# A change to a kernel

A Trainium2 kernel in raw Bass. Each change is traced through the code before it is run; then its result is given, and at the end why.

## The inputs

From the reference program:

~~~python
kernel_name = 'mk_early_fusion_d1_tok_img1024_r4_e2f5bb'
~~~

The reference program's inputs, by name, type and shape:

~~~text
x: float32 [64, 3, 128, 128]
txt: float32 [64, 77, 256]
L0_tok_pixel_masks: float32 [4, 1, 168, 168]
L0_tok_conv_w: float32 [256, 3, 14, 14]
L0_tok_class_emb: float32 [256]
L0_tok_la_ln_q_g: float32 [256]
L0_tok_la_ln_q_b: float32 [256]
L0_tok_la_wq: float32 [256, 256]
L0_tok_la_ln_kv_g: float32 [256]
L0_tok_la_ln_kv_b: float32 [256]
L0_tok_la_wkv: float32 [256, 512]
L0_tok_la_proj_w: float32 [256, 256]
L0_tok_la_proj_b: float32 [256]
L0_tok_ga_ln_q_g: float32 [256]
L0_tok_ga_ln_q_b: float32 [256]
L0_tok_ga_wq: float32 [256, 256]
L0_tok_ga_ln_kv_g: float32 [256]
L0_tok_ga_ln_kv_b: float32 [256]
L0_tok_ga_wkv: float32 [256, 512]
L0_tok_ga_proj_w: float32 [256, 256]
L0_tok_ga_proj_b: float32 [256]
L0_tok_mod_w: float32 [256, 256]
L0_tok_mod_b: float32 [256]
L0_attn_w_qkv: float32 [768, 256]
L0_attn_w_proj: float32 [256, 256]
L0_attn_b_proj: float32 [256]
L0_attn_q_gamma: float32 [16]
L0_attn_q_beta: float32 [16]
L0_attn_k_gamma: float32 [16]
L0_attn_k_beta: float32 [16]
L0_ffn_W_lin: float32 [256, 256]
L0_ffn_b_lin: float32 [256]
L0_ffn_gate_w: float32 [8, 256]
L0_ffn_left: float32 [8, 256, 4]
L0_ffn_right: float32 [8, 4, 256]
~~~

## The kernel

This version passes the check below. Parts that the changes do not touch are left out, as marked.

~~~python
import numpy as np
import concourse.bass as bass
import concourse.mybir as mybir
from contextlib import ExitStack
F32 = mybir.dt.float32
F32R = mybir.dt.float32r
BF16 = mybir.dt.bfloat16
ALU = mybir.AluOpType
ACT = mybir.ActivationFunctionType
AX_X = mybir.AxisListType.X
P = 128
C = 256
CC = C // P
IMAGES = 64
# ... lines 15 to 17 left out
CELLS = GRID * GRID
TXT = 77
SEQ = WINDOWS + 1 + TXT
# ... lines 21 to 24 left out
STEP_B = 13
STEP_W = STEP_B * WINDOWS
STEPS = -(-IMAGES // STEP_B)
# ... lines 28 to 30 left out
HEADS, HD = 16, 16
GB = 4
GROUPS = IMAGES // GB
GT = GB * SEQ
TILES = 3
TP = GT // TILES
QUADS = HEADS // 4
ROW = 32
SP = SEQ + 1
EXPERTS, RANK = 8, 4
LR = EXPERTS * RANK
FFN_N = C + LR + EXPERTS
ROWS = ['la_proj_b', 'class_emb', 'ga_ln_q_g', 'ga_ln_q_b', 'ga_proj_b', 'mod_b', 'b_proj', 'b_lin']
TOKEN_ROWS = 6
COLS = ['la_ln_q_g', 'la_ln_kv_g', 'ga_ln_kv_g', 'la_ln_q_b', 'la_ln_kv_b', 'ga_ln_kv_b', 'mod_b', 'class_emb', 'ga_proj_b']
# ... lines 46 to 53 left out
class Split:
    def __init__(self, hi, lo):
        self.hi, self.lo = hi, lo
    def chunks(self, pick, n=CC):
        return Split([pick(self.hi, c) for c in range(n)], [pick(self.lo, c) for c in range(n)])
class Constants:
    def __init__(self, nc, ctx):
        def sb(name, shape, dt=F32):
            return ctx.enter_context(nc.sbuf_tensor(name, shape, dt))
# ... lines 63 to 68 left out
        self.right = sb("right", [TILES * LR + 1, TILES, C])
# ... lines 70 to 72 left out
        self.w_mean = sb("w_mean", [P, CC, 2 * HEADS])
        self.rope_in = sb("rope_in", [TP, TILES, 2, HD])
        self.rope_g = sb("rope_g", [TP, 8, HD])
        self.rope_s = sb("rope_s", [TP, TILES, 2, HD])
        self.tabs = sb("tabs", [TP, 3, TILES, 2, HD])
        self.earlier = sb("earlier", [TP, EXPERTS, EXPERTS])
        self.pick_row = sb("pick_row", [P, QUADS, SEQ], BF16)
        self.patT = sb("patT", [P, CC, ALL_W])
        self.clsT = sb("clsT", [P, CC, IMAGES])
        self.eps5 = sb("eps5", [P, 1])
        names = "w_mm w_sub w_ok w_high w_low rope_in tab_ok zeroed filled dve_1 act_1 pool_1"
# ... lines 84 to 90 stand in the diff
        self.raw = [raw[:, :, 0:2 * C], raw[:, :, 2 * C:3 * C]]
        self.uncentred = self.raw + [self.w_f[:]]
    def load_tables(self, nc, sp, io):
        sp.dma_start(self.b_proj[:], io['rows'][TOKEN_ROWS].unsqueeze(0).broadcast_to([P, C])
                     ).then_inc(self.S['rope_in'], 16)
        sp.dma_start(self.rope_in[:], io['rope']).then_inc(self.S['rope_in'], 16)
        sp.dma_start(self.rope_g[:], io['rope_g'].unsqueeze(0).broadcast_to([TP, 8, HD])).then_inc(self.S['rope_in'], 16)
    LOADS = 3 + 1 + TILES + 1
    def load_weights(self, nc, sp, io):
        sources = (io['w_qkv'][:, 0:2 * C], io['w_qkv'][:, 2 * C:3 * C], io['w_ffn'], io['w_proj'])
# ... lines 101 to 103 left out
        for t in range(TILES):
            sp.dma_start(self.right[LR * t:LR * (t + 1), t], io['right']).then_inc(self.w_in, 16)
        sp.dma_start(self.right[TILES * LR:TILES * LR + 1], io['rows'][TOKEN_ROWS + 1:TOKEN_ROWS + 2].unsqueeze(1).broadcast_to(
            [1, TILES, C])).then_inc(self.w_in, 16)
    def fill_early(self, nc, pool, link):
# ... lines 109 to 114 left out
        nc.gpsimd.memset(self.right[:], 0.0).then_inc(self.S['zeroed'], 1)
# ... lines 116 to 149 left out
    def high(self, nc, act, n):
# ... lines 151 to 154 left out
        nc.scalar.copy(w.hi[:].bitcast(F32R), raw).then_inc(self.S['w_high'], 1)
# ... lines 156 to 169 left out
def table(text):
    return [(name, int(k), int(time)) for name, k, time in (step.split('.') for step in text.split())]
# ... lines 172 to 183 left out
def wait(engine, semaphore, n):
    if n > 0:
        engine.wait_ge(semaphore, n)
# ... lines 187 to 205 left out
X_SLOTS, XS_SLOTS, PE_SLOTS, XT_SLOTS, KV_SLOTS = 3, 3, 4, 3, 6
GV = C + LH
def patch_tokens(nc, io, consts, h_dram, sem):
    with ExitStack() as ctx:
        def sb(name, shape, dt=F32):
            return ctx.enter_context(nc.sbuf_tensor(name, shape, dt))
# ... lines 212 to 217 left out
        w_proj, w_gproj, w_mod = (sb(n, [P, CC, C]) for n in ("w_proj", "w_gproj", "w_mod"))
        w_g = sb("w_g", [P, CC, GV])
        rows = sb("rows", [P, TOKEN_ROWS, C])
        cols = sb("cols", [P, len(COLS), CC])
# ... lines 222 to 226 left out
        lnv, rstd = sb("lnv", [P, 2, CELLS]), sb("rstd", [P, 2, CELLS])
# ... lines 228 to 232 left out
        agg, agg_2, aggT = sb("agg", [P, C]), sb("agg_2", [P, C]), sb("aggT", [P, CC, STEP_W])
# ... lines 234 to 236 left out
        gv, gw = sb("gv", [P, GV]), sb("gw", [P, C])
# ... lines 238 to 242 left out
        xT = Split(sb("pT_hi", [P, XT_SLOTS, CC, STEP_W]), sb("pT_lo", [P, XT_SLOTS, CC, STEP_W]))
# ... lines 244 to 258 left out
        p_T = ctx.enter_context(nc.psum_tensor("p_T", [P, 4, P], F32))
        p_mm = ctx.enter_context(nc.psum_tensor("p_mm", [P, 2 * C], F32))
# ... lines 261 to 265 left out
        S = {**{n: sem(n) for n in names}, **consts.loads}
        x_in = [S[f"x_in{n}"] for n in range(X_SLOTS)]
        st_rows = [S[f"st_rows{n}"] for n in range(2)]
        st_txt = S['st_txt']
        PREPARED = 3
        CENTRE_PE, CENTRE_DVE = (3, 5, 6), (3, 4, 6)
# ... lines 272 to 280 left out
        def sync(sp):
# ... lines 282 to 284 left out
            def step(name, s, k):
                M, half = WIN[s], s % 2
                if name == 'x':
# ... lines 288 to 290 left out
                    if s == 0 and k == 0:
                        weight(w_conv_raw, 'conv_w', 'wc_in')
                        sp.dma_start(cols[:], io['cols']).then_inc(S['cols_in'], 16)
# ... lines 294 to 314 left out
                if name == 'rows':
                    sp.wait_ge(S['patch'], s + 1)
                    sp.dma_start(h_rows[STEP_B * s:STEP_B * s + M // WINDOWS, 0:WINDOWS], patch[0:M, half]).then_inc(st_rows[half], 16)
                if name == 'cls':
                    sp.wait_ge(S['cls_ok'], s + 1)
                    sp.dma_start(h_rows[STEP_B * s:STEP_B * s + M // WINDOWS, WINDOWS], cls_out[0:M // WINDOWS, half]
                                 ).then_inc(st_rows[half], 16)
            return step
        def gpsimd(pool, link, clear):
# ... lines 324 to 333 left out
            def step(name, s, k):
# ... lines 335 to 355 left out
                if name == 'vw':
# ... lines 357 to 364 left out
                    if s == STEPS - 1 and k == 0:
                        pool.wait_ge(S['conv'], CELLS * STEPS)
                        pool.wait_ge(S['kv_mm'], CELLS * STEPS)
                        pool.wait_ge(S['stat'], CELLS * STEPS)
                        pool.wait_ge(S['red'], (CELLS - 1) * STEPS)
                        clear()
            return step
        def scalar(act, link):
# ... lines 373 to 384 left out
            nc.scalar.copy(w_conv.hi[:].bitcast(F32R), w_conv_raw).then_inc(S['w_hi'], 1)
            def step(name, s, k):
                M, half, n = WIN[s], s % 2, CELLS * s + k
                nb = M // WINDOWS
                if name == 'xhi':
# ... lines 390 to 394 left out
                    nc.scalar.copy(xs.hi[:, n % XS_SLOTS, :, 0:M].bitcast(F32R), raw).then_inc(S['xs_hi'], 1)
# ... lines 396 to 469 left out
        def vector(dve, link):
# ... lines 471 to 514 left out
            def step(name, s, k):
                M, half, n = WIN[s], s % 2, CELLS * s + k
                nb = M // WINDOWS
                if name == 'stats':
# ... lines 519 to 529 left out
                    if k == 0:
                        wait(dve, S['rstd'], s - 1)
                    moments(pe[0:M, n % PE_SLOTS], stats[0:M, half, k], mv[0:M, half, k], 'stat')
                if name == 'xlo':
                    dve.wait_ge(S['xT_out'], n + 1)
                    nc.vector.tensor_tensor(xT.lo[:, n % XT_SLOTS, :, 0:M].bitcast(F32R), p_xT[:, n % 2, 0:CC, 0:M],
                                            xT.hi[:, n % XT_SLOTS, :, 0:M], ALU.subtract).then_inc(S['xT_lo'], 1)
# ... lines 537 to 551 left out
                if name == 'prod':
                    dve.wait_ge(S['q_ok'], s + 1)
                    dve.wait_ge(S['kv_out'], CELLS * s + LOAD_CELLS * (k + 1))
                    part = kv[0:M, ring(s, k), :, 0:C]
# ... lines 556 to 561 left out
                if name == 's_max':
                    shape = [M, CELLS, LH]
                    dve.wait_ge(S['score'], PIECES * (s + 1))
                    dve.wait_ge(S['rstd'], s + 1)
# ... lines 566 to 573 left out
                if name == 'att':
# ... lines 575 to 580 left out
                    nc.vector.tensor_tensor(a, a, rstd[0:M, half].unsqueeze(2).broadcast_to(shape), ALU.mult).then_inc(S['att'], 1)
# ... lines 582 to 590 left out
                        nc.vector.tensor_tensor(agg[0:M], agg[0:M], agg_2[0:M], ALU.add).then_inc(S['agg'], 1)
# ... lines 592 to 608 left out
                if name == 'patch':
                    dve.wait_ge(S['mod'], s + 1)
                    wait(dve, st_rows[half], 32 * (s // 2))
# ... lines 612 to 639 left out
                if name == 'cls':
                    dve.wait_ge(S['cl'], s + 1)
                    wait(dve, st_rows[half], 32 * (s // 2))
# ... lines 643 to 649 left out
        def tensor(pe_, freed):
            def use(bank, semaphore, n):
                take(pe_, freed, (bank,), semaphore, n)
            def mm(out, lhs, rhs):
                for c, (a, b) in enumerate(zip(lhs, rhs)):
                    mm_ = nc.tensor.matmul(out, a, b, start=(c == 0), stop=(c == len(lhs) - 1))
                return mm_
            def mm_split(out, lhs, rhs):
                parts = [(lhs.hi, rhs.hi), (lhs.hi, rhs.lo), (lhs.lo, rhs.hi)]
                return mm(out, [x.bitcast(F32R) for a, _ in parts for x in a], [x.bitcast(F32R) for _, b in parts for x in b])
            def transpose(out, x, M):
                for c in range(CC):
                    mm_ = nc.tensor.transpose(out[:, c, 0:M], x[:, c * P:(c + 1) * P], ident[0:M, 0:M])
                return mm_
            def chunks(w):
                return [w[:, c] for c in range(CC)]
            def bias_and_mean(n, bias, mean, w):
                pe_.wait_ge(S['wide'], (1, 0, 2).index(n) + 1)
                mm(bias, chunks(beta_wide[:, n]), chunks(w))
                mm(mean, chunks(gamma_wide[:, n]), chunks(w)).then_inc(S['b_mm'], 1)
# ... lines 670 to 678 left out
            def prepare_class(part):
# ... lines 680 to 683 left out
                if part == 1:
# ... lines 685 to 687 left out
                    mm(p_mm[:, 0:C], chunks(cls_T), chunks(w_gq)).then_inc(S['cls_pe'], 1)
                if part == 2:
# ... lines 690 to 692 left out
                    mm(p_mm[:, 0:GV], chunks(beta_wide[:, 2]), chunks(w_g)).then_inc(S['b_mm'], 1)
                    use('T', S['wg_ok'], CC)
                    mm(p_T[:].rearrange("p c n -> p (c n)")[:, 0:GV], chunks(gamma_wide[:, 2]), chunks(w_g)).then_inc(S['b_mm'], 1)
            pe_.wait_ge(consts.S['filled'], 1)
            prepare_kv()
            def step(name, s, k):
                M, half, n = WIN[s], s % 2, CELLS * s + k
                nb = M // WINDOWS
                if name == 'conv':
# ... lines 702 to 705 left out
                    if s == PREPARED - 1 and k in CENTRE_PE:
                        part = CENTRE_PE.index(k)
# ... lines 708 to 713 left out
                    mm_split(p_conv[0:M, n % 2, 0:C], xs.chunks(lambda x, j: x[:, n % XS_SLOTS, j, 0:M], KCH),
                             w_conv.chunks(lambda x, j: x[:, j], KCH)).then_inc(S['conv'], 1)
                if name == 'xT':
                    use(f'X{n % 2}', S['xT_lo'], n + 1)
                    pe_.wait_ge(S['pe_out'], n + 1)
                    transpose(p_xT[:, n % 2], pe[0:M, n % PE_SLOTS], M).then_inc(S['xT'], 1)
                if name == 'kv':
# ... lines 721 to 724 left out
                    mm_split(p_kv[0:M, n % 2], xT.chunks(lambda x, c: x[:, n % XT_SLOTS, c, 0:M]),
                             w_kv.chunks(lambda x, c: x[:, c])).then_inc(S['kv_mm'], 1)
# ... lines 727 to 730 left out
                if name == 'q':
# ... lines 732 to 735 left out
                    mm(p_mm[0:M, 0:C], [redT[:, c, 0:M] for c in range(CC)], chunks(w_q)).then_inc(S['q_mm'], 1)
# ... lines 737 to 740 left out
                if name == 'proj':
# ... lines 742 to 745 left out
                    mm(p_mm[0:M, 0:C], [aggT[:, c, 0:M] for c in range(CC)], chunks(w_proj)).then_inc(S['proj'], 1)
# ... lines 747 to 750 left out
                if name == 'mod':
                    use('M', S['patch'], s + 1)
                    pe_.wait_ge(S['loT_out'], s + 1)
                    mm(p_mm[0:M, 0:C], [loT[:, c, 0:M] for c in range(CC)], chunks(w_mod)).then_inc(S['mod'], 1)
                if name == 'gv':
# ... lines 756 to 759 left out
                    mm(p_mm[0:M, 0:GV], [loT[:, c, 0:M] for c in range(CC)], chunks(w_g)).then_inc(S['gv_mm'], 1)
# ... lines 761 to 772 left out
                if name == 'ga':
# ... lines 774 to 777 left out
                    for c in range(CC):
                        mm_ = nc.tensor.matmul(p_T[:, c, 0:nb], gw[0:M, P * c:P * (c + 1)], pick[0:M, 0:nb], start=True, stop=True)
                    mm_.then_inc(S['ga'], 1)
                if name == 'cl':
                    use('M', S['cls_ok'], s + 1)
                    pe_.wait_ge(S['ga_out'], s + 1)
                    g = [gaT[:, c, 0:nb] for c in range(CC)]
                    mm(p_mm[0:nb, 0:C], g, chunks(w_gproj))
                    for half_ in range(CC):
                        mm_ = mm(p_mm[:, C + ROW * half_:C + ROW * half_ + nb], [w_gproj[:, c, P * half_:P * (half_ + 1)] for c in range(CC)], g)
                    mm_.then_inc(S['cl'], 1)
# ... lines 789 to 795 stand in the diff
GROUP_DVE = table("""stats.0.-405 stats.1.-329 stats.2.-179 eps.0.-86 rotate.0.-85 ss.0.-48 rotate.1.-14 ss.1.53 rotate.2.128
# ... lines 797 to 817 stand in the diff
            return ctx.enter_context(nc.sbuf_tensor(name, shape, dt, side='right'))
        def ps(name, shape, dt=F32):
            return ctx.enter_context(nc.psum_tensor(name, shape, dt))
        ident, ident_b, tabs, earlier, pick_row = consts.ident, consts.ident_b, consts.tabs, consts.earlier, consts.pick_row
        w_qk, w_v, w_p, w_f, right = consts.w_qk, consts.w_v, consts.w_p, consts.w_f, consts.right
        eps5 = consts.eps5
# ... lines 824 to 830 stand in the diff
        ss, ss_ln, ss_rs = sb("ss", [TP, 2, 2 * HEADS]), sb("ss_ln", [TP, 2, 2 * HEADS]), sb("ss_rs", [TP, 2, 2 * HEADS])
        t1, t2 = sb("t1", [TP, 2, 2 * C]), sb("t2", [TP, 2, 2 * C])
        qkT = sb("qkT", [P, 2, 4, GT])
        qr = sb("qr", [P, 2, QUADS, GT + 2])
# ... lines 835 to 841 stand in the diff
        on = sb("on", [SEQ, 2, C])
        onT = sb("onT", [P, 2, CC, GT])
        hb, h2 = sb("hb", [TP, TILES, C]), sb("h2", [TP, 2, TILES, C])
        c_st, c_mv = sb("c_st", [TP, TILES, 6]), sb("c_mv", [TP, 2, TILES, 2])
        c_ln, c_rs = sb("c_ln", [TP, 2, TILES]), sb("c_rs", [TP, 2, TILES])
        yT = sb("yT", [P, 2, CC, TP])
        f = sb("f", [TP, 2, TILES, FFN_N])
        g_max, g_sum, g_rs = sb("g_max", [TP, TILES]), sb("g_sum", [TP, TILES]), sb("g_rs", [TP, TILES])
# ... lines 850 to 856 stand in the diff
        p_o = ps("p_o", [P, 512])
        p_n = ps("p_n", [P, 512])
        p_c = ps("p_c", [P, 512])
        BANKS = {'A': ('V0',), 'S': ('V1', 'X0', 'X1', 'K0'), 'O': ('K1',), 'N': ('T',), 'C': ('M',)}
        CONVS, ROWS_OUT = CELLS * STEPS, 32
        names = ("set_0 "
                 "a_var eps_ok a_rstd x_ok xhi xlo qk sq_ok rot_ok ss_ok ss_rstd rope_ok qkT_ok qkT_out v_mm v_out "
                 "s_peak s_max mT mT_out s_mm s_exp pv o_out oN o_norm oB oB_out "
                 "hb_ok proj h2_ok c_var c_rstd yT_ok yT_out ffn ffn_out fb_ok "
                 "g_m g_exp pairs rank_in rank_ok tw_ok twT_ok twT_out lora out_ok").split()
# ... lines 867 to 873 stand in the diff
        out_group = out_flat.rearrange("(g t p) c -> g t p c", t=TILES, p=TP)
        txt_cols = io['txt_cols'].rearrange("(c p) b s -> c p b s", c=CC)
        def by_head(view):
            return view.rearrange("p (k h d) -> p k h d", k=2, d=HD)
        def table(n, t):
            return tabs[:, n, t].unsqueeze(2).broadcast_to([TP, 2, HEADS, HD])
        def images(view):
            return view.rearrange("p c (b s) -> p c b s", b=GB)
        def last_step(g):
            return (GB * (g + 1) - 1) // STEP_B
        def sync(sp):
            def step(name, g, k):
                half = g % 2
                if name == 'rows':
                    s = last_step(g)
                    for part in range(2):
                        wait(sp, W[f'st_rows{part}'], ROWS_OUT * len(range(part, s + 1, 2)))
                    if g == 0:
                        sp.wait_ge(W['st_txt'], 16 * 4)
                        sp.wait_ge(W['wg_ok'], CC)
# ... lines 894 to 897 left out
                if name == 'cols':
                    if g == 0:
                        sp.wait_ge(W['wg_ok'], CC)
                        sp.wait_ge(consts.S['w_low'], 2)
                    wait(sp, S['xlo'], g - 1)
# ... lines 903 to 914 stand in the diff
                    wait(sp, S['qkT_out'], 3 * g + k + 2)
                    wait(sp, S['s_mm'], GB * (g - 1))
                    c0, c1 = K_COLS[k]
                    for a in range(QUADS):
                        r = slice(64 * (a % 2), 64 * (a % 2) + 64)
                        sp.dma_start(qr[0:P:2, half, a, c0:c1], qkT[r, half, a // 2, c0:c1]).then_inc(k_in[half][k], 16)
                        sp.dma_start(kr[0:P:2, half, a, c0:c1], qkT[r, half, 2 + a // 2, c0:c1]).then_inc(k_in[half][k], 16)
                if name == 'store':
                    wait(sp, S['out_ok'], 3 * g + k + 1)
                    sp.dma_start(out_group[g, k], out_sb[:, k]).then_inc(stored[k], 16)
            return step
        def gpsimd(pool, link):
            ready = counted(pool, S['set_0'])
# ... lines 928 to 934 stand in the diff
                    n = GB * WINDOWS
                    pool.wait_ge(W['patT_out'], last_step(g) + 1)
                    pool.wait_ge(W['cls_ok'], last_step(g) + 1)
                    if g == 0:
                        pool.wait_ge(W['wg_ok'], CC)
                        pool.wait_ge(consts.S['w_low'], 2)
                    nc.gpsimd.tensor_copy(images(x[:, half])[:, :, :, 0:WINDOWS], consts.patT[:, :, n * g:n * (g + 1)].rearrange(
                        "p c (b s) -> p c b s", b=GB))
                    nc.gpsimd.tensor_copy(images(x[:, half])[:, :, :, WINDOWS], consts.clsT[:, :, GB * g:GB * (g + 1)]
                                          ).then_inc(S['x_ok'], 1)
                if name == 'xlo':
                    wait(pool, S['xhi'], g + 1)
                    nc.gpsimd.tensor_tensor(xT.lo[:, half].bitcast(F32R), x[:, half], xT.hi[:, half],
# ... lines 948 to 956 left out
                if name == 'shift':
                    nc.gpsimd.tensor_tensor(by_head(t1[:, b]), by_head(t1[:, b]), table(2, k), ALU.add).then_inc(S['rope_ok'], 1)
                if name == 'hb':
                    if k == 0:
                        pool.wait_ge(h_in[g % H_SLOTS], 16 * (g // H_SLOTS + 1))
                    if g == 0 and k == 0:
                        pool.wait_ge(W['agg'], STEPS)
# ... lines 964 to 970 left out
                if name == 'above':
                    wait(pool, S['pairs'], g + 1)
                    shape = [TP, TILES, EXPERTS, EXPERTS]
                    link(nc.gpsimd.tensor_tensor(g_eq[:], g_eq[:], earlier[:].unsqueeze(1).broadcast_to(shape), ALU.mult))
                    nc.gpsimd.tensor_tensor(g_gt[:], g_gt[:], g_eq[:], ALU.add).then_inc(S['rank_in'], 1)
            return step, clear
        def scalar(act, link):
            def step(name, g, k):
                half, b = g % 2, (3 * g + k) % 2
# ... lines 980 to 994 stand in the diff
                if name == 'sq':
                    wait(act, S['qk'], n3)
                    wait(act, S['ss_ok'], n3 - 2)
                    nc.scalar.activation(sq[:, b], p_a[0:TP, :], ACT.Square).then_inc(S['sq_ok'], 1)
                if name == 'rstd_r':
                    wait(act, S['ss_ok'], n3)
                    link(nc.scalar.activation(ss_ln[:, b], ss[:, b], ACT.Ln, bias=epsb[:, half, k:k + 1], scale=1.0 / HD))
                    nc.scalar.activation(ss_rs[:, b], ss_ln[:, b], ACT.Exp, scale=-0.5).then_inc(S['ss_rstd'], 1)
                if name == 'qkT':
                    wait(act, S['qkT_ok'], n3)
                    if g >= 2 and k != 1:
                        act.wait_ge(k_in[half][k // 2], 16 * 2 * QUADS * (g // 2))
# ... lines 1007 to 1021 stand in the diff
                if name == 'exp':
                    wait(act, S['s_mm'], n4)
                    if n4 == 1:
                        act.wait_ge(W['agg'], STEPS)
                    wait(act, S['pv'], n4 - 2)
                    nc.scalar.activation(prT[:, k % 2], p_s[0:SEQ, :, 0:QUADS * SEQ], ACT.Exp,
                                         scale=HD ** -0.5).then_inc(S['s_exp'], 1)
                if name == 'oT':
                    wait(act, S['pv'], n4)
                    wait(act, S['oN'], n4 - 2)
                    nc.scalar.copy(oT[:, k % 2], p_o[:, 0:4 * SEQ].rearrange("p (c q) -> p c q", c=4)).then_inc(S['o_out'], 1)
                if name == 'oB':
                    wait(act, S['oB'], n4)
# ... lines 1035 to 1038 left out
                if name == 'rstd_c':
                    wait(act, S['c_var'], 3 * g + 3)
                    link(nc.scalar.activation(c_ln[:, half], c_mv[:, half, :, 1], ACT.Ln, bias=eps5[0:TP, 0:1]))
                    nc.scalar.activation(c_rs[:, half], c_ln[:, half], ACT.Exp, scale=-0.5).then_inc(S['c_rstd'], 1)
                if name == 'yT':
                    wait(act, S['yT_ok'], n3)
                    wait(act, S['ffn'], n3 - 2)
                    nc.scalar.copy(yT[:, b], p_c[:, 0:CC * TP].rearrange("p (c n) -> p c n", c=CC)).then_inc(S['yT_out'], 1)
                if name == 'ffn':
# ... lines 1048 to 1051 left out
                    nc.scalar.activation(f[:, half, k], p_c[0:TP, 0:FFN_N], ACT.Identity,
                                         scale=c_rs[:, half, k:k + 1]).then_inc(S['ffn_out'], 1)
# ... lines 1054 to 1056 left out
                if name == 'twT':
                    wait(act, S['twT_ok'], g + 1)
                    wait(act, S['lora'], 2 * g)
                    nc.scalar.copy(twT[0:TILES * LR], p_c[0:TILES * LR, 0:TP]).then_inc(S['twT_out'], 1)
            return step
        def vector(dve, link):
            def step(name, g, k):
                half, b = g % 2, (3 * g + k) % 2
                n3, n4 = 3 * g + k + 1, GB * g + k + 1
                if name == 'stats':
                    if k == 0:
                        dve.wait_ge(h_in[g % H_SLOTS], 16 * (g // H_SLOTS + 1))
                        wait(dve, S['a_rstd'], g - 1)
# ... lines 1070 to 1087 left out
                if name == 'ss':
                    nc.vector.reduce_sum(ss[:, b], sq[:, b].rearrange("p (h d) -> p h d", d=HD), AX_X).then_inc(S['ss_ok'], 1)
                if name == 'max':
                    if g == 0 and k == 0:
                        dve.wait_ge(S['set_0'], MX_SET)
                    dve.wait_ge(S['s_peak'], n4)
# ... lines 1094 to 1096 left out
                if name == 'norm':
                    dve.wait_ge(S['oN'], n4)
                    wait(dve, S['oB'], n4 - 2)
                    o3 = p_n[0:SEQ, :].rearrange("p (h e) -> p h e", e=2 * HD)
                    link(nc.vector.reciprocal(rd[:], o3[:, :, HD]))
                    nc.vector.tensor_tensor(on[:, k % 2].rearrange("p (h d) -> p h d", d=HD), o3[:, :, 0:HD],
                                            rd[:].unsqueeze(2).broadcast_to([SEQ, HEADS, HD]), ALU.mult).then_inc(S['o_norm'], 1)
# ... lines 1104 to 1126 left out
                if name == 'weigh':
# ... lines 1128 to 1133 left out
                    link(nc.vector.tensor_tensor(g_w[:], g_w[:], g_rs[:].unsqueeze(2).broadcast_to([TP, TILES, EXPERTS]),
                                                 ALU.mult))
                    nc.vector.tensor_tensor(
                        tw[:].rearrange("p t (e r) -> p t e r", r=RANK),
                        f[:, half, :, C:C + LR].rearrange("p t (e r) -> p t e r", r=RANK),
                        g_w[:].unsqueeze(3).broadcast_to([TP, TILES, EXPERTS, RANK]), ALU.mult).then_inc(S['tw_ok'], 1)
# ... lines 1140 to 1145 stand in the diff
                                            ALU.add).then_inc(S['out_ok'], 1)
            return step
        def tensor(pe, freed):
            def use(bank, semaphore, n):
                take(pe, freed, BANKS[bank], semaphore, n)
            def mm(out, lhs, rhs):
                for c, (a, b) in enumerate(zip(lhs, rhs)):
                    mm_ = nc.tensor.matmul(out, a, b, start=(c == 0), stop=(c == len(lhs) - 1))
                return mm_
            def mm_split(out, lhs, rhs):
                parts = [(lhs.hi, rhs.hi), (lhs.hi, rhs.lo), (lhs.lo, rhs.hi)]
                return mm(out, [x_.bitcast(F32R) for a, _ in parts for x_ in a], [x_.bitcast(F32R) for _, b in parts for x_ in b])
            def step(name, g, k):
                half, b = g % 2, (3 * g + k) % 2
                n3, n4 = 3 * g + k + 1, GB * g + k + 1
                def rows(part, j, a, n):
                    return part[ROW * j:ROW * (j + 1), half, a, k * SEQ:k * SEQ + n]
                if name == 'qk':
                    use('A', S['rot_ok'], n3)
# ... lines 1165 to 1167 left out
                    mm_split(p_a[0:TP, :], xT.chunks(lambda x_, c: x_[:, half, c, TP * k:TP * (k + 1)]),
                             w_qk.chunks(lambda x_, c: x_[:, c])).then_inc(S['qk'], 1)
                if name == 'qkT':
                    use('A', S['qkT_out'], n3)
                    pe.wait_ge(S['rope_ok'], n3)
                    for c in range(4):
# ... lines 1174 to 1185 stand in the diff
                    use('S', S['s_exp'], n4)
                    if k % 2 == 0:
                        pe.wait_ge(k_in[half][k // 2], 16 * 2 * QUADS * (g // 2 + 1))
                    for a in range(QUADS):
                        for j in range(4):
                            mm_ = nc.tensor.matmul(p_s[0:SEQ, j, a * SP:(a + 1) * SP], rows(qr, j, a, SEQ).bitcast(F32R),
                                                   rows(kr, j, a, SP).bitcast(F32R), start=True, stop=True,
                                                   skip_group_check=True)
                    mm_.then_inc(S['s_peak'], 1)
                if name == 'mT':
                    if n4 == 1:
                        pe.wait_ge(consts.S['filled'], 2)
                    pe.wait_ge(S['s_max'], n4)
                    nc.tensor.matmul(p_s[:, 0, 0:SEQ], mx[:, k % 2].rearrange("p j e -> p (j e)"),
                                     ident_b[0:SEQ, 0:SEQ], start=True, stop=True).then_inc(S['mT'], 1)
                if name == 'scores':
                    pe.wait_ge(S['mT_out'], n4)
                    for a in range(QUADS):
# ... lines 1204 to 1207 left out
                        for j in range(4):
                            mm_ = nc.tensor.matmul(p_s[0:SEQ, j, a * SEQ:(a + 1) * SEQ], rows(kr, j, a, SEQ),
                                                   rows(qr, j, a, SEQ), start=False, stop=True, skip_group_check=True)
                    mm_.then_inc(S['s_mm'], 1)
# ... lines 1212 to 1222 stand in the diff
                    use('N', S['o_norm'], n4)
                    pe.wait_ge(S['o_out'], n4)
                    for c in range(4):
                        mm_ = nc.tensor.transpose(p_n[0:SEQ, c * P:(c + 1) * P], oT[:, k % 2, c], ident[:])
                    mm_.then_inc(S['oN'], 1)
                if name == 'oB':
                    use('N', S['oB_out'], n4)
                    pe.wait_ge(S['o_norm'], n4)
                    for c in range(CC):
                        mm_ = nc.tensor.transpose(p_n[:, c * SP:c * SP + SEQ], on[:, k % 2, c * P:(c + 1) * P],
                                                  ident[0:SEQ, 0:SEQ])
                    mm_.then_inc(S['oB'], 1)
                if name == 'proj':
# ... lines 1236 to 1239 left out
                    pe.wait_ge(S['oB_out'], GB * g + min(k + 1, GB - 1) + 1)
                    mm(p_c[0:TP, 0:C], [onT[:, half, c, TP * k:TP * (k + 1)] for c in range(CC)],
                       [w_p[:, c] for c in range(CC)]).then_inc(S['proj'], 1)
                if name == 'yT':
                    use('C', S['yT_out'], n3)
                    pe.wait_ge(S['h2_ok'], n3)
                    for c in range(CC):
                        mm_ = nc.tensor.transpose(p_c[:, c * TP:(c + 1) * TP], h2[:, half, k, c * P:(c + 1) * P],
                                                  ident[0:TP, 0:TP])
                    mm_.then_inc(S['yT_ok'], 1)
# ... lines 1250 to 1259 left out
                if name == 'lora':
                    use('C', S['out_ok'], 3 * g + LORA_TILES[k][-1] + 1)
                    if g == 0 and k == 0:
                        pe.wait_ge(S['set_0'], TW_SET)
                    pe.wait_ge(S['twT_out'], g + 1)
                    for n, tile in enumerate(LORA_TILES[k]):
                        mm_ = nc.tensor.matmul(p_c[0:TP, n * C:(n + 1) * C], twT[:], right[:, tile], start=True, stop=True)
                    mm_.then_inc(S['lora'], 1)
# ... lines 1268 to 1274 left out
        consts = Constants(nc, ctx)
# ... lines 1276 to 1301 left out
def arrays_of(inputs):
# ... lines 1303 to 1307 left out
    x_cols = np.zeros((STEPS, KROWS * KCH, CELLS * STEP_W), x.dtype)
    for s, m in enumerate(WIN):
        part = x[:, STEP_W * s:STEP_W * s + m, :].transpose(0, 2, 1)
        x_cols[s, :PIXELS, :CELLS * m] = part.reshape(PIXELS, CELLS * m)
    conv_w = np.zeros((KROWS * KCH, C), a['conv_w'].dtype)
    conv_w[:PIXELS] = a['conv_w'].reshape(C, PIXELS).T
    vec = {**a, 'b_lin': a['b_lin']}
    half = HD // 2
    rope_g = np.stack([a['q_gamma'], a['k_gamma'], np.roll(a['q_gamma'], half), np.roll(a['k_gamma'], half),
                       a['q_beta'], a['k_beta'], np.roll(a['q_beta'], half), np.roll(a['k_beta'], half)])
    inv = (1.0 / 10000.0 ** (np.arange(half, dtype=np.float32) / half)).astype(np.float32)
    ang = np.outer(np.arange(GT) % SEQ, inv).astype(np.float32)
    sin = np.concatenate([-np.sin(ang), np.sin(ang)], axis=1)
# ... lines 1321 to 1331 stand in the diff
        out[n] = a[n]
    return {k: np.ascontiguousarray(v) for k, v in out.items()}
def kernel(**inputs):
    import concourse.bacc as bacc
# ... lines 1336 to 1344 left out
~~~

## The check

Each version is built for the chip and then run in the instruction-level simulator with its race detector on. The run must end, and the outputs must be finite and agree with the reference within bounds. A version can fail by a data race, a semaphore race, a deadlock, NaN or inf, wrong values, a read of memory that it has not written, or a refusal by the build. The simulator fills memory that was never written with NaN and refuses most reads of bytes that still belong to an earlier tile. The race detector takes semaphore waits and drains, with what follows from them, as order. Queue order serves between TensorE's matmuls and transposes, except in the row-tile case below; on another engine it does not order a compute instruction's write after an earlier compute instruction's read, whatever the distance. It also counts as data races, when nothing orders them, two engines on one PSUM bank and 32-partition quadrant, reads included; two matmuls from different row tiles of one tiling mode into one bank and quadrant; and two Pool instructions in which different Q7 cores both read or both write the same 16 partitions, the cores being counted from each operand's start partition. A wait on an engine's compute instruction covers its earlier compute instructions. Most reads of SBUF or PSUM bytes last written under another tensor's name are refused, padding included.

## Change 1, to the kernel above

~~~diff
--- before.py
+++ after.py
@@ -84,7 +84,7 @@
         self.S = {n: ctx.enter_context(nc.semaphore("k_" + n)) for n in names.split()}
         self.w_in = ctx.enter_context(nc.semaphore("k_w_in"))
         loads = "wc_in cols_in wl_in wq_in rows_in wg_in wt_in x_in0 x_in1 x_in2 st_rows0 st_rows1 st_txt"
-        moves = "h_in0 h_in1 h_in2 h_in3 xT_in0 xT_in1 r_in0 r_in1 k_in00 k_in01 k_in10 k_in11"
+        moves = "h_in0 h_in1 h_in2 h_in3 xT_in0 xT_in1 v_in0 v_in1 k_in00 k_in01 k_in10 k_in11"
         self.loads = {n: ctx.enter_context(nc.semaphore("l_" + n)) for n in (loads + " " + moves).split()}
         self.stored = [ctx.enter_context(nc.semaphore(f"stored{t}")) for t in range(TILES)]
     def place_raw(self, raw):
@@ -789,7 +789,7 @@
             return step
     return sync, gpsimd, scalar, vector, tensor, S
 GROUP_ACT = table("""xhi.0.-161 sq.0.-92 rstd_r.0.-40 sq.1.-21 rstd_a.0.-2 qkT.0.86 rstd_r.1.91 sq.2.110 qkT.1.158 rstd_r.2.187
-                qkT.2.242 mT.0.281 exp.0.297 v.0.312 v.1.316 mT.1.343 v.2.346 v.3.354 exp.1.360 oT.0.389
+                qkT.2.242 mT.0.281 exp.0.297 v.0.45 v.1.49 mT.1.343 v.2.184 exp.1.360 oT.0.389
                 mT.2.414 oT.1.428 exp.2.433 oB.0.482 mT.3.499 oT.2.505 oB.1.510 exp.3.517 oB.2.572 oT.3.581
                 yT.0.639 oB.3.682 yT.1.713 rstd_c.0.744 ffn.0.751 ffn.1.783 yT.2.802 ffn.2.832 gate.0.898
                 twT.0.963""")
@@ -797,21 +797,23 @@
                 ss.2.179 max.0.254 max.1.321 max.2.382 norm.0.433 norm.1.454 max.3.475 norm.2.522 h2.0.592
                 stats_c.0.596 norm.3.637 h2.1.659 stats_c.1.663 h2.2.731 stats_c.2.736 logits.0.869 rank.0.915
                 weigh.0.933 out.0.985 out.1.989 out.2.1182""")
-GROUP_PE = table("""qk.0.-111 qk.1.-38 qkT.0.78 qk.2.92 qkT.1.151 qkT.2.231 peak.0.246 mT.0.276 scores.0.284 v.0.294 peak.1.314
-                pv.0.318 v.1.325 mT.1.339 scores.1.348 peak.2.375 oN.0.405 mT.2.409 pv.1.411 scores.2.420
+GROUP_PE = table("""qk.0.-111 qk.1.-38 qkT.0.78 qk.2.92 qkT.1.151 qkT.2.231 peak.0.246 mT.0.276 scores.0.284 v.0.20 peak.1.314
+                pv.0.318 v.1.165 mT.1.339 scores.1.348 peak.2.375 oN.0.405 mT.2.409 pv.1.411 scores.2.420
                 oN.1.444 peak.3.459 oB.0.464 oB.1.492 mT.3.494 pv.2.495 scores.3.504 oN.2.514 oB.2.553
                 proj.0.556 pv.3.566 oN.3.629 yT.0.634 proj.1.646 oB.3.660 yT.1.706 proj.2.719 ffn.0.737
                 ffn.1.769 yT.2.791 ffn.2.812 twT.0.957 lora.0.973 lora.1.1175""")
 GROUP_POOL = table("""xc.0.-372 xlo.0.-130 add.0.-56 scale.0.-32 shift.0.-21 add.1.4 scale.1.99 shift.1.125 add.2.145 scale.2.194
                 shift.2.212 hb.0.406 hb.1.464 hb.2.513 base.0.883 above.0.891 base.1.976 base.2.1049""")
-GROUP_SP = table("""cols.0.-564 rows.0.-555 place.0.165 rstd.0.218 place.1.249 store.0.1164 store.1.1183 store.2.1368""")
+GROUP_SP = table("""cols.0.-564 rows.0.-555 values.0.55 place.0.165 values.1.190 place.1.249 store.0.1164 store.1.1183 store.2.1368""")
 GROUP_PERIOD, GROUP_START = 289, 2100
 H_SLOTS = 4
 QR_KR_SET, MX_SET, VP_SET, TW_SET = 2, 3, 4, 5
 LORA_TILES = [(0, 1), (2,)]
 K_COLS = [(0, 2 * TP), (2 * TP, GT)]
-SEGMENTS = [(b, t, max(SEQ * b, TP * t), min(SEQ * (b + 1), TP * (t + 1))) for b in range(GB) for t in range(TILES)
-            if max(SEQ * b, TP * t) < min(SEQ * (b + 1), TP * (t + 1))]
+V_TILES = [(0, 1), (2,)]
+SEGMENTS = [[(b, t, max(SEQ * b, TP * t), min(SEQ * (b + 1), TP * (t + 1))) for b in range(GB) for t in tiles
+             if max(SEQ * b, TP * t) < min(SEQ * (b + 1), TP * (t + 1))] for tiles in V_TILES]
+V_PARTS = [sorted({n for n, part in enumerate(SEGMENTS) for segment in part if segment[0] == b}) for b in range(GB)]
 def attention_ffn(nc, io, consts, h_dram, out_flat, sem, W):
     with ExitStack() as ctx:
         def sb(name, shape, dt=F32):
@@ -824,7 +826,6 @@
         h = sb("h", [TP, H_SLOTS, TILES, C])
         a_st, a_mv = sb("a_st", [TP, TILES, 6]), sb("a_mv", [TP, 2, TILES, 2])
         epsb, a_ln, a_rs = sb("epsb", [TP, 2, TILES]), sb("a_ln", [TP, 2, TILES]), sb("a_rs", [TP, 2, TILES])
-        v_rs = sb("v_rs", [SEQ, 2, GB])
         x = sb("x", [P, 2, CC, GT])
         xT = Split(sb("xT_hi", [P, 2, CC, GT]), sb("xT_lo", [P, 2, CC, GT]))
         sq = sb("sq", [TP, 2, 2 * C])
@@ -835,7 +836,9 @@
         kr = sb("kr", [P, 2, QUADS, GT + 2])
         mx = sb("mx", [SEQ, 2, 4, ROW], BF16)
         mxT = sb("mxT", [P, 2, SEQ], BF16)
-        vp = sb("vp", [SEQ, 2, GB, HEADS, 2 * HD])
+        vp = sb("vp", [SEQ, 2, GB, 2 * HD, HEADS])
+        vt = sb("vt", [TP, 2, TILES, C])
+        twT = sb("twT", [TILES * LR + 1, TP])
         prT = sb("prT", [SEQ, 2, 4, QUADS * SEQ])
         oT = sb("oT", [P, 2, 4, SEQ])
         rd = sb("rd", [SEQ, HEADS])
@@ -850,7 +853,6 @@
         g_e, g_rank, g_w = (sb(n, [TP, TILES, EXPERTS]) for n in ("g_e", "g_rank", "g_w"))
         g_gt, g_eq = (sb(n, [TP, TILES, EXPERTS, EXPERTS]) for n in ("g_gt", "g_eq"))
         tw = sb("tw", [TP, TILES, LR])
-        twT = sb("twT", [TILES * LR + 1, TP])
         out_sb = sb("out_sb", [TP, TILES, C])
         p_a = ps("p_a", [P, 512])
         p_s = ps("p_s", [P, 4, 512])
@@ -867,7 +869,7 @@
         S = {n: sem("b_" + n) for n in names}
         h_in = [consts.loads[f"h_in{n}"] for n in range(H_SLOTS)]
         x_in = [consts.loads[f"xT_in{n}"] for n in range(2)]
-        r_in = [consts.loads[f"r_in{n}"] for n in range(2)]
+        v_in = [consts.loads[f"v_in{n}"] for n in range(2)]
         k_in = [[consts.loads[f"k_in{half}{n}"] for n in range(2)] for half in range(2)]
         stored = consts.stored
         h_group = h_dram.rearrange("(g t p) c -> g p t c", t=TILES, p=TP)
@@ -903,12 +905,13 @@
                     for c in range(CC):
                         sp.dma_start(images(x[:, half])[:, c, :, WINDOWS + 1:], txt_cols[c, :, GB * g:GB * (g + 1)]
                                      ).then_inc(x_in[half], 16)
-                if name == 'rstd':
-                    wait(sp, S['a_rstd'], g + 1)
-                    wait(sp, S['v_out'], GB * (g - 1))
-                    for b, t, n0, n1 in SEGMENTS:
-                        sp.dma_start(v_rs[n0 - SEQ * b:n1 - SEQ * b, half, b:b + 1],
-                                     a_rs[n0 - TP * t:n1 - TP * t, half, t:t + 1]).then_inc(r_in[half], 16)
+                if name == 'values':
+                    sp.wait_ge(S['v_out'], TILES * g + V_TILES[k][-1] + 1)
+                    wait(sp, S['pv'], GB * (g - 1))
+                    wait(sp, v_in[k], 16 * len(SEGMENTS[k]) * g)
+                    for b, t, n0, n1 in SEGMENTS[k]:
+                        sp.dma_start(vp[n0 - SEQ * b:n1 - SEQ * b, half, b, 0:HD, :].rearrange("p d h -> p (d h)"),
+                                     vt[n0 - TP * t:n1 - TP * t, half, t]).then_inc(v_in[k], 16)
                 if name == 'place':
                     if g < 2:
                         sp.wait_ge(S['set_0'], QR_KR_SET)
@@ -928,7 +931,7 @@
             def clear():
                 for part in (qr, kr, mx):
                     ready(nc.gpsimd.memset(part[:], 0.0))
-                ready(nc.gpsimd.memset(vp[:, :, :, :, HD:], 1.0))
+                ready(nc.gpsimd.memset(vp[:, :, :, HD:], 1.0))
             def step(name, g, k):
                 half, b = g % 2, (3 * g + k) % 2
                 if name == 'xc':
@@ -980,15 +983,14 @@
                 n3, n4 = 3 * g + k + 1, GB * g + k + 1
                 if name == 'rstd_a':
                     wait(act, S['a_var'], 3 * g + 3)
-                    if g >= 2:
-                        act.wait_ge(r_in[half], 16 * len(SEGMENTS) * (g // 2))
+                    wait(act, S['v_out'], TILES * (g - 1))
                     link(nc.scalar.activation(a_ln[:, half], a_mv[:, half, :, 1], ACT.Ln, bias=eps5[0:TP, 0:1]))
                     nc.scalar.activation(a_rs[:, half], a_ln[:, half], ACT.Exp, scale=-0.5).then_inc(S['a_rstd'], 1)
                 if name == 'xhi':
                     act.wait_ge(x_in[half], 16 * CC * (g // 2 + 1))
                     wait(act, S['x_ok'], g + 1)
                     wait(act, S['qk'], 3 * (g - 1))
-                    wait(act, S['v_mm'], 2 * (g - 1))
+                    wait(act, S['v_mm'], len(V_TILES) * (g - 1))
                     if g == 0:
                         act.wait_ge(W['conv'], CONVS)
                     nc.scalar.copy(xT.hi[:, half].bitcast(F32R), x[:, half]).then_inc(S['xhi'], 1)
@@ -1007,15 +1009,14 @@
                     nc.scalar.copy(qkT[:, half, :, TP * k:TP * (k + 1)],
                                    p_a[:, 0:4 * TP].rearrange("p (c n) -> p c n", c=4)).then_inc(S['qkT_out'], 1)
                 if name == 'v':
-                    if g < 2 and k == 0:
-                        act.wait_ge(S['set_0'], VP_SET)
-                    wait(act, S['v_mm'], 2 * g + k // 2 + 1)
-                    if k == 0:
-                        act.wait_ge(r_in[half], 16 * len(SEGMENTS) * (g // 2 + 1))
-                    wait(act, S['pv'], GB * (g - 2) + k + 1)
-                    nc.scalar.activation(vp[0:SEQ, half, k, :, 0:HD],
-                                         p_a[0:SEQ, C * (k % 2):C * (k % 2 + 1)].rearrange("p (h d) -> p h d", d=HD),
-                                         ACT.Identity, scale=v_rs[:, half, k:k + 1]).then_inc(S['v_out'], 1)
+                    if g == 0 and k == 0:
+                        act.wait_ge(W['kv_mm'], CONVS)
+                    act.wait_ge(S['v_mm'], len(V_TILES) * g + k // 2 + 1)
+                    act.wait_ge(S['a_rstd'], g + 1)
+                    for n in range(2):
+                        wait(act, v_in[n], 16 * len(SEGMENTS[n]) * (g - 1))
+                    nc.scalar.activation(vt[:, half, k], p_a[0:TP, C * (k % 2):C * (k % 2 + 1)], ACT.Identity,
+                                         scale=a_rs[:, half, k:k + 1]).then_inc(S['v_out'], 1)
                 if name == 'mT':
                     wait(act, S['mT'], n4)
                     nc.scalar.copy(mxT[:, k % 2], p_s[:, 0, 0:SEQ]).then_inc(S['mT_out'], 1)
@@ -1140,6 +1141,9 @@
                 if name == 'out':
                     dve.wait_ge(S['lora'], 2 * g + k // 2 + 1)
                     dve.wait_ge(S['fb_ok'], n3)
+                    if g == 0:
+                        for part in range(2):
+                            dve.wait_ge(W[f'st_rows{part}'], ROWS_OUT * len(range(part, STEPS, 2)))
                     if g >= 1:
                         dve.wait_ge(stored[k], 16 * g)
                     nc.vector.tensor_tensor(out_sb[:, k], p_c[0:TP, C * (k % 2):C * (k % 2 + 1)], h2[:, half, k],
@@ -1174,12 +1178,11 @@
                         mm_ = nc.tensor.transpose(p_a[:, c * TP:(c + 1) * TP], t1[:, b, c * P:(c + 1) * P], ident[0:TP, 0:TP])
                     mm_.then_inc(S['qkT_ok'], 1)
                 if name == 'v':
-                    use('A', S['v_out'], GB * g + 2 * k + 2)
+                    use('A', S['v_out'], TILES * g + V_TILES[k][-1] + 1)
                     pe.wait_ge(S['xlo'], g + 1)
-                    for n in range(2):
-                        image = 2 * k + n
-                        mm_ = mm_split(p_a[0:SEQ, n * C:(n + 1) * C],
-                                       xT.chunks(lambda x_, c: x_[:, half, c, image * SEQ:(image + 1) * SEQ]),
+                    for n, tile in enumerate(V_TILES[k]):
+                        mm_ = mm_split(p_a[0:TP, n * C:(n + 1) * C],
+                                       xT.chunks(lambda x_, c: x_[:, half, c, TP * tile:TP * (tile + 1)]),
                                        w_v.chunks(lambda x_, c: x_[:, c]))
                     mm_.then_inc(S['v_mm'], 1)
                 if name == 'peak':
@@ -1212,11 +1215,14 @@
                 if name == 'pv':
                     use('O', S['o_out'], n4)
                     pe.wait_ge(S['s_exp'], n4)
-                    pe.wait_ge(S['v_out'], n4)
+                    if n4 == 1:
+                        pe.wait_ge(S['set_0'], VP_SET)
+                    for n in V_PARTS[k]:
+                        pe.wait_ge(v_in[n], 16 * len(SEGMENTS[n]) * (g + 1))
                     for a in range(QUADS):
                         for j in range(4):
                             mm_ = nc.tensor.matmul(p_o[ROW * j:ROW * (j + 1), a * SEQ:(a + 1) * SEQ],
-                                                   vp[:, half, k, 4 * a + j, :],
+                                                   vp[:, half, k, :, 4 * a + j],
                                                    prT[:, k % 2, j, a * SEQ:(a + 1) * SEQ], start=True, stop=True)
                     mm_.then_inc(S['pv'], 1)
                 if name == 'oN':
@@ -1321,11 +1327,13 @@
     cos = np.concatenate([np.cos(ang), np.cos(ang)], axis=1)
     rope = np.stack([cos, sin]).reshape(2, TILES, TP, HD).transpose(2, 1, 0, 3)
     wf = np.concatenate([a['W_lin'].T, a['left'].transpose(1, 0, 2).reshape(C, LR), a['gate_w'].T], axis=1)
+    w_qkv = a['w_qkv'].T.copy()
+    w_qkv[:, 2 * C:] = w_qkv[:, 2 * C:].reshape(C, HEADS, HD).transpose(0, 2, 1).reshape(C, C)
     out = {
         'x_cols': x_cols, 'conv_w': conv_w, 'txt': a['txt'], 'txt_cols': a['txt'].transpose(2, 0, 1),
         'rows': np.stack([vec[r] for r in ROWS]),
         'cols': np.stack([vec[c] for c in COLS]).reshape(len(COLS), CC, P).transpose(2, 0, 1),
-        'w_qkv': a['w_qkv'].T, 'w_proj': a['w_proj'].T, 'w_ffn': wf, 'right': a['right'].reshape(LR, C),
+        'w_qkv': w_qkv, 'w_proj': a['w_proj'].T, 'w_ffn': wf, 'right': a['right'].reshape(LR, C),
         'rope_g': rope_g, 'rope': rope.astype(np.float32),
     }
     for n in ('la_wq', 'la_wkv', 'la_proj_w', 'ga_wq', 'ga_wkv', 'ga_proj_w', 'mod_w'):
~~~

### Trace

1. Hunks in order.
 - Semaphores `r_in0/1` become `v_in0/1`.
 - Tables: `v.3` goes from Act, `v.*` moves earlier on Act and PE, and `values.0/1` joins SP.
 - `V_TILES`, a per-part `SEGMENTS` and `V_PARTS` are new.
 - Buffers: `v_rs` goes, `vp` becomes [SEQ,2,GB,32,16], `vt` is new, `twT` moves up.
 - `rstd` DMAs become `values` DMAs, `vt` to `vp`.
 - The ones memset of `vp` is re-indexed.
 - Act: `rstd_a`, `xhi` and `v` change.
 - DVE `out` gains `st_rows` waits.
 - PE: `v` goes by token tile, `pv` gets new waits and a new stationary slice.
 - Host: the v columns of `w_qkv` are permuted.

2. Sizes. `STEP_W = STEP_B * WINDOWS` must fit 128 partitions with 13 images, and with 9 windows SEQ = 87, GT = 348, TP = 116. These fit the shapes printed (4·TP = 464 and 4·SP = 352, both under 512). Tiles start at 0, 116, 232; images at 0, 87, 174, 261. Part 0 has b0/t0 0-87, b1/t0 87-116, b1/t1 116-174 and b2/t1 174-232: four segments. Part 1 has b2/t2 232-261 and b3/t2 261-348: two. `V_PARTS` = [0],[0],[0,1],[1]. Every row of each image is covered once.

3. Are the values right? The host turns column h·16+d into d·16+h. `vt` holds that order, the DMA copies 256 elements into `vp[..., 0:HD, :]` flattened "(d h)", and `vp[:, half, k, :, 4 * a + j]` picks head 4a+j over 32 rows: 16 values, then 16 ones. The output still has 32 rows, values then ones, as `norm` expects with `o3[:, :, HD]`. The scale is now `a_rs[:, half, k:k + 1]`, one value per token of tile k, matching `p_a[0:TP]`. Nothing printed mixes v columns before `w_v`; the weight centring lines are left out, but `w_mean` has only 2·HEADS columns, so it concerns q and k.

4. Operand legality. The stationary slice is [87, 32] with a step of 16 fp32 along the partition, and partitions come from dim 0. The output starts at 32j. The Act scale is [TP,1] and starts at partition 0 like the input. DMA operands start at any partition, e.g. `vp[29:87]` from `vt[0:58]`, with contiguous rows of 1024 bytes and equal shapes. All legal.

5. Bank A counts. PE `v` k=0 writes tiles 0 and 1 to columns 0-255 and 256-511; k=1 writes tile 2 to 0-255. Act reads `C * (k % 2)`: 0, 256, 0. It waits `v_mm` 2g+1, 2g+1, 2g+2. The release counts are 3g+2 and 3g+3, which equal `v_out` after v.1 and v.2. The second `start=True` in one bank clears bits after the first tile's chain has ended, so no partial sum is lost.

6. Do the engine orders agree on bank A? PE by time: qk.0, qk.1, v.0 (20), qkT.0 (78), qk.2 (92), qkT.1 (151), v.1 (165), next group's qk.0 (178), qkT.2 (231). Act: sq.1 (-21), v.0 45, v.1 49, qkT.0 86, sq.2 110, qkT.1 158, v.2 184, next sq.0 197, qkT.2 242. The orders match. The merging code is left out. The `v` entries are now out of time order in the table text, so that code must sort by the number; groups interleaved at 289 need such a merge anyway.

7. `v_in` counts. It rises by 64 (part 0) and 32 (part 1) per group. SP waits `16 * len(SEGMENTS[k]) * g` before issuing group g: 0; 64 for g=1; 960 for g=15. No increments of two groups are in flight together, so the Trainium skill's warning on DMAs sharing a semaphore is met: every wait asks for a full group total. `pv` waits 64(g+1) and/or 32(g+1), at g=0, k=2 both 64 and 32.

8. Reuse of `vt`. Act of group g overwrites what the DMAs of g-2 read; it waits `v_in[n]` for g-1 groups (g=2: 64 and 32). Closed. DMA reads of `vt` wait `v_out` 3g+2 or 3g+3, exact.

9. Reuse of `vp`. Group g waits `pv` 4(g-1): g=2 waits 4, all of group 0. The earlier DMA write is ordered by step 7. The memset covers `HD:` only, disjoint bytes from the DMA, and PE waits `set_0` 4 at the first `pv`; both halves are set by that one memset. Closed for reads.

10. Reuse of `a_rs`. `rstd_a` waits `v_out` 3(g-1), the readers of g-2. `xhi` waits `v_mm` 2(g-1), two per group. Closed.

11. Deadlock? SP `values.0` at 55 needs Act v.1 at 49 and `pv.3` of g-2 at 566-578 = -12. `values.1` at 190 needs v.2 at 184. The `pv` of a group starts at 318. `place.0` at 165 now sits behind `values.0`, which does not depend on it. At g=0 Act waits `W['kv_mm']`, which PE meets from phase 1 work. No cycle in the printed lines.

12. Space. Growth is 6144 - 32 bytes. The right side sums to about 145 KB and the printed constants to about 30 KB, against 208 KiB. It fits.

13. Overlap with phase 1 bytes. Everything after `vp` moves 6 KiB or more deeper, onto patch buffers whose full list is left out. `vt` lies where `prT` began. Its first write waits `W['kv_mm']` CONVS, and `prT` still waits `W['agg']`. `twT` goes between them; its memset is in left-out lines, behind the printed `W['agg']` wait if it stands in the `hb` step. `out_sb`, deepest, now waits `st_rows` 32·3 = 96 and 32·2 = 64, matching two 16-increments per step.

14. Does the first `vp` DMA race with phase 1? Act `v` used to wait `VP_SET`, behind `clear()`, which waits conv, kv_mm, stat and red. `values.0` at g=0 has only `v_out` 2. That implies `kv_mm` CONVS by the new Act wait, `conv` by `xhi`, Pool's earlier queue through `S['xlo']`, and DVE's through `a_rstd` and the bank release `rot_ok` 2. Since the check lets a wait on an engine's compute instruction cover its earlier compute instructions, stat and red are covered if they stand before rotate.1 (2086) and xlo (1970). conv is planned complete by 1939, so the last stat and red likely do stand there; the phase 1 tables are left out.

15. Weighing. Counts, values, layouts and legality all close. The riskiest new access is the first `values` DMA into `vp` without a `set_0` wait, closed by `act.wait_ge(W['kv_mm'], CONVS)` with the `xlo` and `rot_ok` chain; a data race over phase 1 bytes is the remaining possibility. The forecast is a pass.

Verdict before the run: it passes the check (chance of passing: 74 in 100).

### Result

The version passed the check.

## Why change 1 passed

A near version failed with a data race:

~~~text
RaceCondition: Single-core race (core 0)
WRITE(twT) without proper synchronization with prior op READ(gw) which is PE instruction #1392, but this WRITE is only synchronized with PE instructions through #1369.
Prior Instruction I-9064 :  PE Matmult wait:S[gw]>=5 out=[dt.float32@p_T_set:[[512, 128], [1, 12]]] in=[dt.float32@pick_set:[[13, 108], [1, 12]], dt.float32@gw_set:[[256, 108], [1, 128]]] start_tensor_calc=True stop_tensor_calc=True tile_size=(128, 128) tile_position=(0, 0) 
Current Instruction I-1212 :  PL Memset wait:S[agg]>=5 out=[dt.float32@twT_set+11136:[[116, 1], [1, 116]]] mode=Const constant=1065353216  update:S[b_set_0]++1
~~~

From that version to this one:

~~~diff
--- before.py
+++ after.py
@@ -839,4 +839,5 @@
         vp = sb("vp", [SEQ, 2, GB, 2 * HD, HEADS])
         vt = sb("vt", [TP, 2, TILES, C])
+        twT = sb("twT", [TILES * LR + 1, TP])
         prT = sb("prT", [SEQ, 2, 4, QUADS * SEQ])
         oT = sb("oT", [P, 2, 4, SEQ])
@@ -853,5 +854,4 @@
         g_gt, g_eq = (sb(n, [TP, TILES, EXPERTS, EXPERTS]) for n in ("g_gt", "g_eq"))
         tw = sb("tw", [TP, TILES, LR])
-        twT = sb("twT", [TILES * LR + 1, TP])
         out_sb = sb("out_sb", [TP, TILES, C])
         p_a = ps("p_a", [P, 512])
@@ -1142,4 +1142,7 @@
                     dve.wait_ge(S['lora'], 2 * g + k // 2 + 1)
                     dve.wait_ge(S['fb_ok'], n3)
+                    if g == 0:
+                        for part in range(2):
+                            dve.wait_ge(W[f'st_rows{part}'], ROWS_OUT * len(range(part, STEPS, 2)))
                     if g >= 1:
                         dve.wait_ge(stored[k], 16 * g)
~~~

The easiest break is `twT`, moved by placement alone. Buffers on `side='right'` share bytes with phase 1, and the detector wants each new write ordered after earlier reads of those bytes (check's rule and message). `vt` adds 2·3·256·4 = 6144 bytes and `v_rs` gives back 32, so a `twT` left after `tw` lands 6112 bytes deeper. There the near version's memset, `wait:S[agg]>=5`, hit `gw`, which PE instruction #1392 reads under `wait:S[gw]>=5`. The memset was synchronized with PE only through #1369.

With `twT` declared after `vt`, its 464 bytes cover, by the printed sizes, about bytes 6112 to 6576 of the old `prT`, counted from the end next to `vp`; the old `prT` was 11136 bytes long. In the earlier passing kernel those bytes were first written by `exp`, behind `act.wait_ge(W['agg'], STEPS)`. The memset carries the same `agg` wait, so it likely suits the new place, though it writes partition 96, beyond the 87 partitions of the old `prT`.

`out_sb` also moves 6112 bytes deeper. The added waits ask `st_rows0` for 96 and `st_rows1` for 64, that is 32 per step over three and two steps. They likely guard phase 1 output buffers still being read by store DMAs; that race was not run alone.

On a chip. No chip run of this version is shown, and a pass in the simulator leaves that open.

The trace in hindsight. The forecast was right, but its riskiest access was the first `values` DMA, while the near version failed at `twT`. Step 13 decides the case and stops short: it notes that `twT` "goes between them" behind the `agg` wait, without computing that it falls in old `prT` bytes. Step 13 is also false in "Everything after `vp` moves 6 KiB or more deeper": `out_sb` moves 6144 - 32 = 6112 bytes, and `vt` starts 32 bytes shallower than the old `prT`. Step 12 is loose as well: the constants whose declarations are printed add up to about 12 KB, and its "about 30 KB" must include declarations that are left out. The message confirms the guess about the memset's `agg` wait. Step 14 rested on left-out phase 1 tables for stat and red, and steps 6 and 13 on left-out code; the pass settles those doubts for the simulator.

To carry over. When a change adds a buffer to a region that reuses an earlier phase's bytes, recompute where each later buffer lands, and check that its first write waits for the last reader of those bytes, even where its own lines are unchanged.
